# A change to a kernel

A Trainium2 kernel in raw Bass. Each change is traced through the code before it is run; then its result is given, and at the end why.

## The inputs

From the reference program:

~~~python
kernel_name = 'mk_xattn_seq_d4_seqx_r8_91b437'
~~~

The reference program's inputs, by name, type and shape:

~~~text
x: float32 [32, 64, 128]
ctx_1024: float32 [32, 64, 128]
mask_SxS2_ik0: int32 [64, 64]
mask_Bx1x1xS2_if1: int32 [32, 1, 1, 64]
mask_Bx1xSxS2_ff0: float32 [32, 1, 64, 64]
L0_xattn_Wq: float32 [128, 128]
L0_xattn_bq: float32 [128]
L0_xattn_Wk: float32 [128, 128]
L0_xattn_bk: float32 [128]
L0_xattn_Wv: float32 [128, 128]
L0_xattn_bv: float32 [128]
L0_xattn_Wo: float32 [128, 128]
L0_xattn_bo: float32 [128]
L0_xattn_ln_gamma: float32 [128]
L0_xattn_ln_beta: float32 [128]
L1_xattn_self_wq: float32 [128, 128]
L1_xattn_self_bq: float32 [128]
L1_xattn_self_wk: float32 [128, 128]
L1_xattn_self_bk: float32 [128]
L1_xattn_self_wv: float32 [128, 128]
L1_xattn_self_bv: float32 [128]
L1_xattn_self_wo: float32 [128, 128]
L1_xattn_self_bo: float32 [128]
L1_xattn_cross_wq: float32 [128, 128]
L1_xattn_cross_bq: float32 [128]
L1_xattn_cross_wk: float32 [128, 128]
L1_xattn_cross_bk: float32 [128]
L1_xattn_cross_wv: float32 [128, 128]
L1_xattn_cross_bv: float32 [128]
L1_xattn_cross_wo: float32 [128, 128]
L1_xattn_cross_bo: float32 [128]
L1_xattn_ff_w1: float32 [128, 512]
L1_xattn_ff_b1: float32 [512]
L1_xattn_ff_w2: float32 [512, 128]
L1_xattn_ff_b2: float32 [128]
L1_xattn_n1_g: float32 [128]
L1_xattn_n1_b: float32 [128]
L1_xattn_n2_g: float32 [128]
L1_xattn_n2_b: float32 [128]
L1_xattn_n3_g: float32 [128]
L1_xattn_n3_b: float32 [128]
L2_xattn_Wt: float32 [128, 128]
L2_xattn_bt: float32 [128]
L2_xattn_Wv: float32 [128, 128]
L2_xattn_bv: float32 [128]
L2_xattn_Wg: float32 [128, 256]
L2_xattn_bg: float32 [128]
L2_xattn_gamma: float32 [128]
L2_xattn_beta: float32 [128]
L3_xattn_ln1_w: float32 [128]
L3_xattn_ln2_w: float32 [128]
L3_xattn_Wq: float32 [128, 1024]
L3_xattn_Wk: float32 [128, 256]
L3_xattn_Wv: float32 [128, 256]
L3_xattn_Wo: float32 [1024, 128]
L3_xattn_Wgate: float32 [128, 512]
L3_xattn_Wup: float32 [128, 512]
L3_xattn_Wdown: float32 [512, 128]
~~~

## The kernel

This version passes the check below. Parts that the changes do not touch are left out, as marked.

~~~python
from contextlib import ExitStack
import numpy as np
import concourse.bass as bass
from concourse import mybir
F32 = mybir.dt.float32
BF16 = mybir.dt.bfloat16
I32 = mybir.dt.int32
ALU = mybir.AluOpType
ACT = mybir.ActivationFunctionType
AX = mybir.AxisListType
B, S, D = 32, 64, 128
H, DH = 16, 8
GB = 4
GT = GB * S
NG = B // GB
NT = B * S // 128
TG = GT // 128
NPH = 3
NP = H // 2
FF = 512
FT = FF // 128
NKV, HD3 = 4, 64
NQ3 = H // 2
# ... lines 24 to 26 left out
CV = {n: i for i, n in enumerate(
    ["g0", "b0"] + [f"{k}{p}" for p in range(NPH) for k in ("bq", "bk", "bv")] + [f"b1_{i}" for i in range(FT)]
    + ["bt", "bvis", "bg", "ln1", "ln2"] + [f"hm{c}" for c in range(4)])}
RV = {n: i for i, n in enumerate(["bo0", "bo1", "bo2", "b2", "g1", "be1", "g2", "be2", "g3", "be3", "g4", "be4"])}
C_ID, C_E2, C_E1, C_SA, C_SB, C_S2, C_ROPEQ, C_COS, C_SIN, C_END = 0, 128, 256, 384, 512, 640, 768, 896, 960, 1024
# ... lines 32 to 39 stand in the diff
    c[p, C_ID + p] = 1.0
    for col in range(128):
        c[p % S == col % S, C_E2 + col] = 1.0
        c[(p < S) & (p % S == col % S), C_E1 + col] = 1.0
        c[p % 32 == col % S, C_SA + col] = 1.0
        c[p % 32 == col % S - 32, C_SB + col] = 1.0
        c[p % 32 == col // S, C_S2 + col] = 1.0
    inv = (np.float32(1.0) / np.float32(10000.0) ** (np.arange(0, HD3, 2, dtype=np.float32) / np.float32(HD3)))
    ang = np.arange(S, dtype=np.float32)[:, None] * inv[None, :].astype(np.float32)
# ... lines 49 to 55 stand in the diff
def build(nc, dr, out):
    with ExitStack() as ctx:
        def sb(name, shape, dt=F32):
            return ctx.enter_context(nc.sbuf_tensor(name, shape, dt))
        def sem(name):
# ... lines 61 to 75 stand in the diff
        a3_t = late[:, :].rearrange("p (a n q) -> p a n q", a=2, n=8)
        m3 = late[:, 0:B * S].rearrange("p (b k) -> p b k", b=B)
        mcross = late[:, B * S:B * S + NT * S].bitcast(I32).rearrange("p (n k) -> p n k", k=S)
        ctx_tok = sb("ctx_tok", [128, NT, D])
        cst = sb("cst", [128, C_END])
        cv = sb("cv", [128, len(CV)])
        rv = sb("rv", [128, len(RV), D])
        idb = sb("idb", [128, NSEL, 128], BF16)
        ones = sb("ones", [128, 128])
        wa = sb("wa", [128, NPH, 4, 128])
# ... lines 86 to 92 stand in the diff
        wg3 = sb("wg3", [128, 2, FF])
        wd3 = sb("wd3", [128, FT, D])
        mself = sb("mself", [128, 2, S], I32)
        bself = sb("bself", [128, 2, S], BF16)
        bcross = sb("bcross", [128, NT, S], BF16)
        m3a = sb("m3a", [128, B, S], BF16)
        m3b = sb("m3b", [128, B, S], BF16)
        neghalf = sb("neghalf", [128, 64])
        qs = sb("qs", [128, 4])
        qg = sb("qg", [128, 4, 4])
# ... lines 103 to 105 left out
        probs_t = sb("probs_t", [128, 2, 512])
# ... lines 107 to 117 left out
        shared = sb("shared", [128, 4096])
# ... lines 119 to 153 left out
        kc = sb("kc", [128, TG, NK3])
        ks = wa[:, :, :, :].rearrange("p a b c -> p (a b c)")[:, FT * GT:FT * GT + TG * NK3]\
# ... lines 156 to 162 left out
        hm = a_tok
        sqm = y[:, 0, :, :]
        ssm = sb("ssm", [128, 2, TG])
        msm = sb("msm", [128, 2, TG])
# ... lines 167 to 200 stand in the diff
        slot = {use: n for n, use in enumerate(order)}
        def filled(what, g):
            return slot[what, g] + 1
        def ring_bank(n):
            return (4, 7)[n % 2] if n < NEARLY else RING3[n % len(RING3)]
        def before(n):
            return max((m for m in range(n) if ring_bank(m) == ring_bank(n)), default=None)
        def bank_of(what, g):
            return ps[:, ring_bank(slot[what, g]), :]
        def released(what, g):
            mine = what in BY_ACT
            return (sm["a_use" if mine else "d_use"],
                    sum((w in BY_ACT) == mine for w, _ in order[:slot[what, g] + 1]))
        NW = NPH * NG
# ... lines 215 to 230 left out
        def _(eng):
            x_v = dr["x_tok"].rearrange("(n p) d -> p n d", p=128)
            wa_v = wa[:, :, :, :].rearrange("p a b c -> p (a b c)")
            eng.dma_start(wa_v[:, 0:4 * 128], dr["wa"][:, 0:4 * 128]).then_inc(sm["ld_w0"], 16)
            eng.dma_start(x_all[:, 0:TG, :], x_v[:, 0:TG, :]).then_inc(sm["ld_x0"], 16)
            eng.dma_start(ctx_t[:, 0:GT], dr["ctx_t"][:, 0:GT]).then_inc(sm["ld_ctx0"], 16)
            eng.dma_start(x_all[:, TG:NT, :], x_v[:, TG:NT, :]).then_inc(sm["ld_x"], 16)
            eng.dma_start(ctx_t[:, GT:], dr["ctx_t"][:, GT:]).then_inc(sm["ld_ctx"], 16)
            eng.dma_start(wa_v[:, 4 * 128:], dr["wa"][:, 4 * 128:]).then_inc(sm["ld_wa"], 16)
            eng.wait_ge(sm["pz"], 2)
            for r in range(RG):
                eng.dma_start(mself[32 * r:32 * r + 32, :, :], dr["mask_self"].rearrange("(s r) k -> r s k", s=2))\
                   .then_inc(sm["ld_m"], 16)
                eng.dma_start(mcross[32 * r:32 * r + 2, :, :], dr["mask_cross"].rearrange("(n b) k -> b n k", b=2))\
                   .then_inc(sm["ld_m"], 16)
            eng.dma_start(w1[:, :], dr["w1"]).then_inc(sm["ld_w"], 16)
            eng.dma_start(w2[:, :, :], dr["w2"].rearrange("(t p) n -> p t n", p=128)).then_inc(sm["ld_w"], 16)
            eng.dma_start(wl2[:, :, :].rearrange("p a b -> p (a b)"), dr["wl2"]).then_inc(sm["ld_w"], 16)
            m3_src = dr["mask_l3"].rearrange("b q k -> q b k")
            for half in range(2):
                eng.dma_start(m3[half * S:(half + 1) * S, :, :], m3_src).then_inc(sm["ld_w3"], 16)
            eng.dma_start(ctx_tok[:, :, :], dr["ctx_tok"].rearrange("(n p) d -> p n d", p=128)).then_inc(sm["ld_w3"], 16)
            for t, n in ((wq3[:, :, :].rearrange("p a b -> p (a b)"), "wq3"),
# ... lines 254 to 257 left out
                eng.dma_start(t, dr[n]).then_inc(sm["ld_w3"], 16)
            o_v = out.rearrange("(n p) d -> p n d", p=128)
            for g in range(NG):
                eng.wait_ge(*released("md", g))
# ... lines 262 to 265 left out
        LD_M = 16 * 2 * RG
        @block.tensor
        def _(pe):
# ... lines 269 to 275 stand in the diff
                ph, g = divmod(w, NG)
                if ph == 0:
                    pe.wait_ge(sm["ln0"], g + 1)
                elif ph == 1:
# ... lines 280 to 284 left out
                src = xn_all if ph == 0 else x_all
# ... lines 286 to 291 left out
            def project_qk(w):
                ph = w // NG
                pe.wait_ge(sm["act_in"], w + 1)
                if w == 0:
                    pe.wait_ge(sm["quant"], 1)
                    pe.wait_ge(sm["ld_ctx0"], 16)
                elif w == 1:
                    pe.wait_ge(sm["ld_ctx"], 16)
                elif w == NG:
                    pe.wait_ge(sm["ld_wa"], 16)
                mm(A[:, 0:GT], wa[:, ph, 0, :], in_t[:, w % 2, :], start=True, stop=True)
                mm(A[:, GT:2 * GT], wa[:, ph, 1, :], kv_src(w), start=True, stop=True).then_inc(sm["pe_qk"], 1)
# ... lines 304 to 310 left out
            def scores(w):
# ... lines 312 to 320 left out
                rows = [slice(32 * r, 32 * r + 32) for r in range(RG)]
# ... lines 322 to 333 left out
                for t in range(TG):
                    for b2 in range(2):
                        cols = slice((TG * t + b2) * S, (TG * t + b2) * S + S)
                        for r in range(RG):
                            ins = mm(ps[b2 * S:b2 * S + S, S_BANK[r], t * 256:t * 256 + 256], q_t[rows[r], w % 2, cols],
                                     r_op[rows[r], w % 2, :, cols], start=(ph == 0 and t == 0), stop=False,
                                     skip_group_check=True)
# ... lines 341 to 346 left out
            def transpose_probs(w, r):
# ... lines 348 to 351 left out
                bank = ring_of("p", w, r)
# ... lines 353 to 377 left out
            def out_features(w):
                pe.wait_ge(sm["dve_atok"], w + 1)
                pe.wait_ge(*ring_released("f", w, 0))
                bank = ring_of("f", w, 0)
# ... lines 382 to 435 left out
            def mlp_up(g):
# ... lines 437 to 439 left out
                for i in range(FT):
                    bank = ((0, 1), (2, 5))[g % 2][i // 2]
# ... lines 442 to 445 left out
            def mlp_down(g):
# ... lines 447 to 449 left out
                for t in range(TG):
                    for i in range(FT):
                        ins = mm(ps[:, A_BANK, t * 128:t * 128 + 128], h_t[:, g % 2, i, t * 128:t * 128 + 128],
                                 w2[:, i, :], start=(i == 0), stop=(i == FT - 1), skip_group_check=True)
                ins.then_inc(sm["f_o"], 1)
            def part_in(what, g):
                if what == "in":
                    pe.wait_ge(sm["h_n"], g + 1)
                    src = [hn[:, g % 2, i, :] for i in range(4)]
# ... lines 459 to 467 stand in the diff
                else:
                    pe.wait_ge(sm["g_f"], g + 1)
                    src = [fus[:, g % 2, i * 128:i * 128 + 128] for i in range(TG)]
                bank = bank_of(what, g)
                for i, a in enumerate(src):
# ... lines 473 to 485 stand in the diff
                return ins
            def part_out(g):
                pe.wait_ge(sm["pv3e"], GB * (g + 1))
                for t in range(TG):
                    for i in range(8):
                        ins = mm(bank_of("out", g)[:, t * 128:t * 128 + 128], a3_t[:, g % 2, i, t * 128:t * 128 + 128],
                                 wo3[:, i, :], start=(i == 0), stop=(i == 7), skip_group_check=True)
                return ins
            def part_text(g):
                pe.wait_ge(*released("l_in", g))
                return mm(bank_of("l_text", g)[:, 0:GT], wl2[:, 0, :], xl_t[:, g % 2, :], start=True, stop=True)
            def part_gate(g):
                pe.wait_ge(*released("l_text", g))
                bank = bank_of("l_gate", g)
# ... lines 500 to 504 left out
            def part_gate_up(g, j, i):
                if (j, i) == (0, 0):
                    pe.wait_ge(*released("m_in", g))
# ... lines 508 to 512 left out
            def part_down(g):
                pe.wait_ge(*released("mu1", g))
# ... lines 515 to 519 left out
            def fill(what, g):
                n = slot[what, g]
                if before(n) is not None:
                    pe.wait_ge(*released(*order[before(n)]))
                elif n == 1:
# ... lines 525 to 531 stand in the diff
                elif what in ("k", "v"):
                    ins = part_kv(what, g)
                elif what == "out":
                    ins = part_out(g)
                elif what == "l_text":
                    ins = part_text(g)
                elif what == "l_gate":
                    ins = part_gate(g)
                elif what == "md":
                    ins = part_down(g)
# ... lines 542 to 565 stand in the diff
                if t >= 1:
                    pe.wait_ge(sm["t3e"], t)
                for c in range(4):
# ... lines 569 to 599 stand in the diff
            mm(ps[:, 0, 0:B], wl2[:, 1, :], vmean[:, :], start=True, stop=True).then_inc(sm["v_pe"], 1)
            pe.wait_ge(sm["v_evac"], 1)
            mm(ps[:, 1, 0:B], wl2[:, 3, :], vp[:, :], start=True, stop=True).then_inc(sm["v_pe"], 1)
            pe.wait_ge(sm["v_evac"], 2)
# ... lines 604 to 614 left out
            pe.wait_ge(sm["ld_w3"], LD_W3)
# ... lines 616 to 619 left out
        def _(act):
            A_ = nc.scalar.activation
            act.dma_start(cst[:, :], dr["cst"]).then_inc(sm["ld_small"], 16)
            act.dma_start(cv[:, :], dr["cv"]).then_inc(sm["ld_small"], 16)
            act.dma_start(rv[:, :, :].rearrange("p a b -> p (a b)"), dr["rv"].partition_broadcast(128))\
               .then_inc(sm["ld_rv"], 16)
            act.wait_ge(sm["ld_small"], 32)
            A_(idb[:, :, :].rearrange("p a b -> p (a b)"), cst[:, 0:128 * NSEL], ACT.Copy).then_inc(sm["cst_bf"], 1)
# ... lines 628 to 635 left out
            def evac_q(w):
# ... lines 637 to 639 left out
                A_(q_t[:, w % 2, :], A[:, 0:GT], ACT.Identity, bias=col(f"bq{w // NG}")).then_inc(sm["act_q"], 1)
            def exps(w, r):
# ... lines 642 to 645 left out
                A_(p3[:, n % 3, :], ps[:, S_BANK[r], :], ACT.Exp, scale=SC8).then_inc(sm["act_exp"], 1)
            def evac_pt(w, r):
                act.wait_ge(sm["pe_pt"], RG * w + r + 1)
                if w >= 2:
                    act.wait_ge(sm["pe_pv"], w - 1)
                A_(pt[:, w % 2, r, :], ring_of("p", w, r), ACT.Copy).then_inc(sm["act_pt"], 1)
            def evac_ot(w):
                act.wait_ge(sm["pe_pv"], w + 1)
                if w >= 2:
                    act.wait_ge(sm["pe_ot"], w - 1)
                A_(o_t[:, w % 2, :], N, ACT.Copy).then_inc(sm["act_ot"], 1)
# ... lines 657 to 702 left out
            def l2_tanh(g):
# ... lines 704 to 706 left out
                A_(gate[:, g % 2, :], gp[:, g % 2, :], ACT.Tanh, bias=bgh[:, :], scale=0.5).then_inc(sm["g_sig"], 1)
            def sq3(g):
                if g >= 2:
                    act.wait_ge(sm["h_n"], g - 1)
                act.wait_ge(sm["g_x"], g + 1)
                for i in range(4):
                    src = x_all[:, TG * g + i, :] if i < 2 else ctx_tok[:, TG * g + i - 2, :]
                    n = 4 * g + i
                    if n >= 2:
                        act.wait_ge(sm["h_sq"], n - 1)
                    A_(sq[:, i % 2, :], src, ACT.Square, accum_out=ss3[:, g % 2, i:i + 1]).then_inc(sm["h_sq"], 1)
            def m_sq(g):
                act.wait_ge(*released("out", g))
                if g >= 2:
                    act.wait_ge(sm["m_n"], g - 1)
                for i in range(TG):
# ... lines 723 to 725 left out
                    A_(sqm[:, i % 2, :], x_all[:, n, :], ACT.Square, accum_out=ssm[:, g % 2, i:i + 1]).then_inc(sm["m_sq"], 1)
            def rms(g):
                gs = g % 2
                act.wait_ge(sm["h_r"], g + 1)
                if g >= 2:
                    act.wait_ge(sm["p_use"], filled("in", g - 2))
                for i in range(4):
                    src = x_all[:, TG * g + i, :] if i < 2 else ctx_tok[:, TG * g + i - 2, :]
                    ins = A_(hn[:, gs, i, :], src, ACT.Copy, scale=rs3[:, gs, i:i + 1])
                ins.then_inc(sm["h_n"], 1)
            def m_rms(g):
                act.wait_ge(sm["m_r"], g + 1)
                if g >= 2:
                    act.wait_ge(sm["p_use"], filled("m_in", g - 2))
# ... lines 740 to 742 left out
            def read(what, g):
                bank = bank_of(what, g)
                gs = g % 2
                act.wait_ge(sm["p_use"], filled(what, g))
# ... lines 747 to 754 left out
                elif what == "l_text":
                    ins = A_(tp_t[:, gs, :], bank[:, 0:GT], ACT.Identity, bias=col("bt"))
                elif what == "l_gate":
                    if g >= 2:
                        act.wait_ge(sm["g_gp"], g - 1)
                    ins = A_(agp[:, gs, :], bank, ACT.Copy)
                elif what == "l_back":
# ... lines 762 to 777 stand in the diff
                A_(th[i], bank_of(f"mg{i}", g), ACT.Tanh, scale=0.5).then_inc(sm["m_th"], 1)
            def exps3(t):
                act.wait_ge(sm["s3x"], t + 1)
# ... lines 781 to 793 stand in the diff
                uses = step(r, u)
                if 0 <= t < B:
                    exps3(t)
                if u == 0 and 0 <= r - 2 < NG:
                    m_sq(r - 2)
                for n in range(7):
                    if ("m_in", r - 2) in uses and n == min(2, uses.index(("m_in", r - 2))):
                        m_rms(r - 2)
                    if n < len(uses):
# ... lines 803 to 805 left out
                        elif what in BY_ACT:
                            read(what, g)
                    if n == 0 and u == 2 and 0 <= r + 3 < NG:
                        l2_exp(r + 3)
                    if n == 1 and u == 3 and 0 <= r + 3 < NG:
# ... lines 811 to 818 stand in the diff
                    rms(r + 2)
            act.wait_ge(sm["v_sum"], 1)
            A_(vmean[:, :], vpool[:, :], ACT.Copy, scale=1.0 / S).then_inc(sm["v_mean"], 1)
            act.wait_ge(sm["v_pe"], 1)
            A_(vp[:, :], ps[:, 0, 0:B], ACT.Identity, bias=col("bvis")).then_inc(sm["v_evac"], 1)
            act.wait_ge(sm["v_pe"], 2)
            A_(gv[:, :], ps[:, 1, 0:B], ACT.Copy).then_inc(sm["v_evac"], 1)
            f_in(0)
            for g in range(NG):
                if g >= 2:
                    act.wait_ge(sm["f_o"], g - 1)
                for i in range(FT):
                    bank = ((0, 1), (2, 5))[g % 2][i // 2]
                    if i % 2 == 0:
                        act.wait_ge(sm["f_h"], 2 * g + i // 2 + 1)
                    ins = A_(h_t[:, g % 2, i, :], ps[:, bank, (i % 2) * GT:(i % 2) * GT + GT], ACT.Gelu, bias=col(f"b1_{i}"))
                    if i % 2:
                        ins.then_inc(sm["f_g"], 1)
                if g + 1 < NG:
                    f_in(g + 1)
                for early in EARLY.get(g, ()):
# ... lines 840 to 846 stand in the diff
        @block.vector
        def _(dve):
            V = nc.vector
            V.memset(ones[:, :], 1.0).then_inc(sm["ones_set"], 1)
            dve.wait_ge(sm["ld_w0"], 16)
# ... lines 852 to 858 stand in the diff
                V.tensor_scalar(*args).then_inc(sm["q_gam"], 1)
                n += 1
                dve.wait_ge(sm["q_gam"], n)
            pos, neg = probs_t[:, 0, :], probs_t[:, 1, :]
# ... lines 863 to 867 left out
            ins.then_inc(sm["q_gc"], 1)
            dve.wait_ge(sm["q_gc"], 1)
            V.tensor_tensor(pos, pos, neg, ALU.subtract).then_inc(sm["q_gc"], 1)
            dve.wait_ge(sm["q_gc"], 2)
            V.tensor_tensor(pos, pos, w, ALU.subtract).then_inc(sm["q_gc"], 1)
            dve.wait_ge(sm["q_gc"], 3)
            V.tensor_tensor(w, w, pos, ALU.add).then_inc(sm["quant"], 1)
            def ln0(g):
                dve.wait_ge(sm["ld_x" if g else "ld_x0"], 16)
# ... lines 877 to 884 left out
                V.tensor_scalar(veps[:, g % 2, :], mv[:, g % 2, :, 1], LN_EPS, None, ALU.add).then_inc(sm["ln0_ve"], 1)
            def masks():
                dve.wait_ge(sm["ld_m"], LD_M)
                V.tensor_scalar(bself[:, :, :], mself[:, :, :], 0.0, MASKED, ALU.is_equal, ALU.mult)
                V.tensor_scalar(bcross[:, :, :], mcross[:, :, :], 0.0, MASKED, ALU.is_equal, ALU.mult).then_inc(sm["m_bias"], 1)
# ... lines 890 to 895 left out
            def evac_v(w):
                dve.wait_ge(sm["pe_v"], w + 1)
                if w == 0:
                    dve.wait_ge(sm["pz"], 5)
                if w >= 3:
                    dve.wait_ge(sm["pe_pv"], w - 2)
                for j in range(2):
                    for b2 in range(2):
                        src = A[b2 * S:b2 * S + S, 0:GT].rearrange("p (m j d) -> p j m d", j=2, d=DH)[:, j]
                        dst = v_bd[j * S:j * S + S, w % 3, b2 * 16:b2 * 16 + 16, j * DH:j * DH + DH]
# ... lines 906 to 926 left out
            def layer_norm(src, n, s, gs, st=st, mv=mv, veps=veps):
# ... lines 928 to 933 left out
                V.tensor_scalar(veps[:, gs, :], mv[:, gs, :, 1], LN_EPS, None, ALU.add).then_inc(sm[s + "ve"], 1)
            def residual(w):
# ... lines 936 to 939 left out
                src = N[:, 0:GT].rearrange("p (t d) -> p t d", d=D)
# ... lines 941 to 947 left out
                V.tensor_tensor(y[:, ws, :, :], src, resb[:, ws, :, :], ALU.add).then_inc(sm["dve_y"], 1)
# ... lines 949 to 951 left out
            def split_mask(step):
                if step == 0:
                    dve.wait_ge(sm["ld_w3"], LD_W3)
                    V.tensor_copy(m3a[:, :, :], m3[:, :, :]).then_inc(sm["m3_split"], 1)
                    dve.wait_ge(sm["m3_split"], 1)
                    V.tensor_tensor(m3[:, :, :], m3[:, :, :], m3a[:, :, :], ALU.subtract).then_inc(sm["m3_split"], 1)
                elif step == 1:
                    dve.wait_ge(sm["m3_split"], 2)
                    V.tensor_copy(m3b[:, :, :], m3[:, :, :]).then_inc(sm["m3_split"], 1)
                    dve.wait_ge(sm["m3_split"], 3)
                    V.tensor_copy(m3a[S:128, :, :], m3b[S:128, :, :]).then_inc(sm["m3_split"], 1)
                elif step == 2:
                    dve.wait_ge(sm["m3_split"], 4)
                    V.tensor_tensor(m3b[:, :, :], m3[:, :, :], m3b[:, :, :], ALU.subtract).then_inc(sm["m3_split"], 1)
            ln0(0)
            ln0(1)
            dve.wait_ge(sm["ld_small"], 32)
# ... lines 969 to 972 left out
            for w in range(NW + 2):
# ... lines 974 to 989 left out
                if w == 2:
                    dve.wait_ge(sm["ld_ctx0"], 16)
                    dve.wait_ge(sm["ld_ctx"], 16)
                    V.tensor_reduce(vpool[:, :], ctx_t[:, :].rearrange("p (b k) -> p b k", k=S), AX.X, ALU.add)\
                        .then_inc(sm["v_sum"], 1)
                if w == 4:
# ... lines 996 to 1004 stand in the diff
                dve.wait_ge(*released("l_gate", g))
                V.tensor_reduce(agm[:, gs, :], agp[:, gs, GT:2 * GT].rearrange("p (b k) -> p b k", k=S), AX.X, ALU.max)\
                    .then_inc(sm["g_max"], 1)
                dve.wait_ge(sm["g_max"], g + 1)
                V.tensor_scalar(agm2[:, gs, :], agm[:, gs, :], -2.0, None, ALU.mult).then_inc(sm["g_max2"], 1)
            def l2_gate(g):
# ... lines 1011 to 1015 left out
                V.tensor_tensor(vpr[:, gs, :], exr[:, gs, :], vph[:, g * GB:g * GB + GB], ALU.mult).then_inc(sm["g_sc"], 1)
# ... lines 1017 to 1023 left out
            def l2_fuse(g):
                gs = g % 2
                dve.wait_ge(sm["g_sig"], g + 1)
                V.scalar_tensor_tensor(wvis[:, gs, :], gate[:, gs, :], 1.0, ex[:, gs, :, :].rearrange("p b k -> p (b k)"),
                                       ALU.add, ALU.mult).then_inc(sm["g_w"], 1)
                dve.wait_ge(sm["g_w"], g + 1)
                if g >= 2:
                    dve.wait_ge(sm["p_use"], filled("l_back", g - 2))
# ... lines 1032 to 1035 left out
            def l2_stats(g):
                dve.wait_ge(*released("l_back", g))
# ... lines 1038 to 1047 left out
            def rms_mean(g):
                dve.wait_ge(sm["h_sq"], 4 * g + 4)
                V.tensor_scalar(ms3[:, g % 2, :], ss3[:, g % 2, :], 1.0 / D, RMS_EPS, ALU.mult, ALU.add)\
                    .then_inc(sm["h_ms"], 1)
            def m_rms_mean(g):
                dve.wait_ge(sm["m_sq"], TG * g + TG)
# ... lines 1054 to 1069 stand in the diff
                kcv = kc[:, :, :].rearrange("p t (n d) -> p (t n) d", d=HD3)
                ksv = ks[:, :, :].rearrange("p t (n d) -> p (t n) d", d=HD3)
                n = TG * NKV
                V.tensor_tensor(kcv, k, cst[:, C_COS:C_COS + HD3].unsqueeze(1).to_broadcast([128, n, HD3]), ALU.mult)
                for j in range(2):
                    tab = cst[:, C_SIN + j * half:C_SIN + j * half + half].unsqueeze(1).to_broadcast([128, n, half])
                    ins = V.tensor_tensor(ksv[:, :, j * half:j * half + half], k[:, :, (1 - j) * half:(2 - j) * half], tab,
                                          ALU.mult)
# ... lines 1078 to 1083 stand in the diff
                return V.tensor_tensor(xs, bank_of(what, g)[:, 0:GT].rearrange("p (t d) -> p t d", d=D), xs, ALU.add)
            def read_gate(g, i):
                dve.wait_ge(sm["m_th"], 2 * g + i + 1)
                return V.scalar_tensor_tensor(th[i], th[i], 1.0, bank_of(f"mg{i}", g), ALU.add, ALU.mult)
            def read_up(g, i):
                dve.wait_ge(*released(f"mg{i}", g))
                return V.scalar_tensor_tensor(h3[:, 2 * i:2 * i + 2, :].rearrange("p n q -> p (n q)"), th[i], 0.5,
                                              bank_of(f"mu{i}", g), ALU.mult, ALU.mult)
            def read(what, g):
                dve.wait_ge(sm["p_use"], filled(what, g))
# ... lines 1094 to 1099 left out
                elif what[1] == "g":
                    ins = read_gate(g, int(what[2]))
                else:
                    ins = read_up(g, int(what[2]))
# ... lines 1104 to 1114 stand in the diff
                dve.wait_ge(sm["s3m"], t + 1)
                V.tensor_tensor(p3[:, t % 3, :].rearrange("p (a k) -> p a k", k=S), bank,
                                mx3[:, t % 3, :].unsqueeze(2).to_broadcast([128, NP, S]), ALU.subtract)\
                    .then_inc(sm["s3x"], 1)
            def sum3(t):
                dve.wait_ge(sm["s3e"], t + 1)
                V.tensor_reduce(sm3[:, t % 3, :], p3[:, t % 3, :].rearrange("p (a k) -> p a k", k=S), AX.X, ALU.add)\
                    .then_inc(sm["s3s"], 1)
                dve.wait_ge(sm["s3s"], t + 1)
                V.reciprocal(rc3[:, t % 3, :], sm3[:, t % 3, :]).then_inc(sm["s3r"], 1)
            def batch_step(r, u):
                t = GB * r + u
                uses = step(r, u)
# ... lines 1128 to 1150 left out
            V.tensor_scalar(bgh[:, :], col("bg"), 0.5, None, ALU.mult).then_inc(sm["v_half"], 1)
            dve.wait_ge(sm["v_half"], 1)
            for g in range(NG):
# ... lines 1154 to 1160 left out
                V.tensor_tensor(y[:, gs, :, :], ps[:, A_BANK, 0:GT].rearrange("p (t d) -> p t d", d=D),
                                resb[:, gs, :, :], ALU.add).then_inc(sm["f_y"], 1)
# ... lines 1163 to 1170 left out
        def _(pool):
            P = nc.gpsimd
            def rsqrt(dst, src, n, done):
                P.tensor_tensor(dst, src, neghalf[:, 0:n], ALU.pow).then_inc(done, 1)
            P.memset(neghalf[:, :], -0.5).then_inc(sm["pz"], 1)
            P.memset(mcross[:, :, :], 0).then_inc(sm["pz"], 1)
            P.memset(v_bd[:, :, :, :], 0.0).then_inc(sm["pz"], 1)
            pool.wait_ge(sm["pz"], 3)
# ... lines 1179 to 1216 left out
            def mask_k(w):
# ... lines 1218 to 1220 left out
                P.tensor_tensor(r_op[:, w % 2, :, :], k_t[:, w % 2, :].unsqueeze(1).to_broadcast([128, 4, GT]),
                                head_masks.unsqueeze(2).to_broadcast([128, 4, GT]), ALU.mult).then_inc(sm["pool_k"], 1)
            ln0_r(0)
            ln0_r(1)
            pool.wait_ge(sm["ld_small"], 32)
# ... lines 1226 to 1228 left out
            pool.wait_ge(sm["ld_rv"], 16)
# ... lines 1230 to 1241 left out
            def f_res(g):
                pool.wait_ge(sm["pool_x"], NG + g + 1)
                if g < 2:
                    pool.wait_ge(sm["dve_y"], NW - 1 + g)
# ... lines 1246 to 1249 left out
            def probs3(t):
                pool.wait_ge(sm["s3r"], t + 1)
                if t >= 2:
                    pool.wait_ge(sm["t3"], t - 1)
                P.tensor_tensor(probs[:, t % 2, :].rearrange("p (a k) -> p a k", k=S),
                                p3[:, t % 3, :].rearrange("p (a k) -> p a k", k=S),
                                rc3[:, t % 3, :].unsqueeze(2).to_broadcast([128, NP, S]), ALU.mult)\
                    .then_inc(sm["s3n"], 1)
            def batch_step(r, u):
                t = GB * r + u
                if u == 3 and 0 <= r + 2 < NG:
                    pool.wait_ge(sm["h_ms"], r + 3)
# ... lines 1262 to 1280 left out
            for r in ROUNDS[2:]:
                for u in range(GB):
                    batch_step(r, u)
_OUT = (B, S, D)
def kernel(**inputs):
    import concourse.bacc as bacc
# ... lines 1287 to 1294 stand in the diff
        return a.reshape(t, 128, -1).transpose(1, 0, 2).reshape(128, -1)
    L1 = "L1_xattn_"
    wa = [i("L0_xattn_Wq").T, i("L0_xattn_Wk").T, i("L0_xattn_Wv").T, i("L0_xattn_Wo").T]
    cols = [i("L0_xattn_ln_gamma"), i("L0_xattn_ln_beta"), i("L0_xattn_bq"), i("L0_xattn_bk"),
            i("L0_xattn_bv")]
    for k in ("self", "cross"):
        wa += [i(f"{L1}{k}_wq"), i(f"{L1}{k}_wk"), i(f"{L1}{k}_wv"), i(f"{L1}{k}_wo")]
        cols += [i(f"{L1}{k}_bq"), i(f"{L1}{k}_bk"), i(f"{L1}{k}_bv")]
    cols += [*i(L1 + "ff_b1").reshape(FT, 128), i("L2_xattn_bt"), i("L2_xattn_bv"), i("L2_xattn_bg"),
             i("L3_xattn_ln1_w"), i("L3_xattn_ln2_w")]
    cols += [(np.arange(128) // DH % 4 == c).astype(np.float32) for c in range(4)]
    rows = [i(n) for n in ("L0_xattn_bo", L1 + "self_bo", L1 + "cross_bo", L1 + "ff_b2", L1 + "n1_g", L1 + "n1_b",
# ... lines 1307 to 1313 stand in the diff
        "x_tok": i("x").reshape(B * S, D), "ctx_tok": ctx, "ctx_t": ctx.T,
        "cst": constants(), "cv": np.stack(cols, 1), "rv": np.stack(rows).reshape(1, -1),
        "wa": np.concatenate(wa, 1), "w1": i(L1 + "ff_w1"), "w2": i(L1 + "ff_w2"),
        "wl2": np.concatenate([i("L2_xattn_Wt").T, i("L2_xattn_Wv").T, wg[:, :D].T, wg[:, D:].T], 1),
        "wq3": wq3.reshape(D, -1), "wk3": wk, "wv3": i("L3_xattn_Wv"), "wo3": p_first(wo3, 8),
# ... lines 1319 to 1330 left out
~~~

## The check

Each version is built for the chip and then run in the instruction-level simulator with its race detector on. The run must end, and the outputs must be finite and agree with the reference within bounds. A version can fail by a data race, a semaphore race, a deadlock, NaN or inf, wrong values, a read of memory that it has not written, or a refusal by the build. The simulator fills memory that was never written with NaN and refuses most reads of bytes that still belong to an earlier tile. The race detector takes semaphore waits and drains, with what follows from them, as order. Queue order serves between TensorE's matmuls and transposes, except in the row-tile case below; on another engine it does not order a compute instruction's write after an earlier compute instruction's read, whatever the distance. It also counts as data races, when nothing orders them, two engines on one PSUM bank and 32-partition quadrant, reads included; two matmuls from different row tiles of one tiling mode into one bank and quadrant; and two Pool instructions in which different Q7 cores both read or both write the same 16 partitions, the cores being counted from each operand's start partition. A wait on an engine's compute instruction covers its earlier compute instructions. Most reads of SBUF or PSUM bytes last written under another tensor's name are refused, padding included.

## Change 1, to the kernel above

~~~diff
--- before.py
+++ after.py
@@ -32,8 +32,8 @@
 NSEL = 6
 NK3 = NKV * HD3
 RG = 4
-S_BANK, PT_BANK, A_BANK, N_BANK, PV_BANK, FIN_BANK = (0, 1, 2, 3), (4, 5), 6, 7, 5, 3
-S3_BANK, PT3_BANK, RING3 = (0, 1), 3, (6, 7, 4, 2)
+S_BANK, PT_BANK, A_BANK, N_BANK, SUM_BANK, FIN_BANK = (0, 1, 2, 3), (4, 5), 6, 7, 5, 3
+S3_BANK, PT3_BANK, PV3_BANK, RING3 = (0, 1), 3, (5, 2), (6, 7, 4)
 def constants():
     c = np.zeros((128, C_END), np.float32)
     p = np.arange(128)
@@ -49,7 +49,7 @@
     ang = np.concatenate([ang, ang], -1)
     cos, sin = np.cos(ang).T.astype(np.float32), np.sin(ang).T.astype(np.float32)
     sin = np.concatenate([-sin[:HD3 // 2], sin[HD3 // 2:]], 0)
-    c[:, C_ROPEQ:C_ROPEQ + 2 * S] = np.tile(np.concatenate([cos, sin], 1), (2, 1)) * np.float32(HD3 ** -0.5)
+    c[:, C_ROPEQ:C_ROPEQ + 2 * S] = np.tile(np.concatenate([cos, -sin], 1), (2, 1)) * np.float32(HD3 ** -0.5)
     c[:, C_COS:C_COS + HD3] = np.concatenate([cos.T, cos.T], 0)
     c[:, C_SIN:C_SIN + HD3] = np.concatenate([sin.T, sin.T], 0)
     return c
@@ -61,15 +61,15 @@
             return ctx.enter_context(nc.semaphore(name))
         x_all = sb("x_all", [128, NT, D])
         wide = sb("wide", [128, 2 * GB * H * S])
-        q3 = wide[:, 0:4096].rearrange("p (a b m q) -> p a b m q", a=2, b=GB, m=NQ3)
-        k3 = wide[:, 4096:6144].rearrange("p (a b n k) -> p a b n k", a=2, b=GB, n=NKV)
-        qc = wide[:, 6144:7168].rearrange("p (a c b q) -> p a c b q", a=2, c=2, b=GB)
+        q3 = wide[:, 0:4096].rearrange("p (c m q) -> p c m q", c=2, m=NQ3)
+        k3 = wide[:, 4096:6144].rearrange("p (g c a k) -> p g c a k", g=2, c=2, a=2)
+        kcs = wide[:, 6144:6656].rearrange("p (t n) -> p t n", t=TG)
         xn_all = wide[:, 0:NT * D].rearrange("p (n d) -> p n d", d=D)
         ctx_t = wide[:, 2048:4096]
         r_op = wide[:, 4096:6144].rearrange("p (a c k) -> p a c k", a=2, c=4)
         k_t = wide[:, 6144:6656].rearrange("p (a k) -> p a k", a=2)
         blocks = sb("blocks", [128, 3584])
-        v3 = blocks[:, 0:2048].rearrange("p (a b n d) -> p a b n d", a=2, b=GB, n=2)
+        v3 = blocks[:, 0:1024].rearrange("p (g t n) -> p g t n", g=2, t=TG)
         v_bd = blocks[:, 0:3072].rearrange("p (a b d) -> p a b d", a=3, b=GB * NP)
         q_t = blocks[:, 3072:3584].rearrange("p (a q) -> p a q", a=2)
         late = sb("late", [128, 2 * 8 * GT])
@@ -86,7 +86,7 @@
         w1 = sb("w1", [128, FF])
         w2 = sb("w2", [128, FT, D])
         wl2 = sb("wl2", [128, 4, D])
-        wq3 = sb("wq3", [128, H, 128])
+        wq3 = sb("wq3", [128, NQ3, 128])
         wk3 = sb("wk3", [128, NK3])
         wv3 = sb("wv3", [128, NKV * HD3])
         wo3 = sb("wo3", [128, 8, D])
@@ -167,34 +167,34 @@
         rsm = sb("rsm", [128, 2, TG])
         ps = ctx.enter_context(nc.psum_tensor("ps", [128, 8, 512], F32))
         ident = cst[:, C_ID:C_ID + 128]
-        A, N, PV = ps[:, A_BANK, :], ps[:, N_BANK, :], ps[:, PV_BANK, :]
+        A, N, QSUM = ps[:, A_BANK, :], ps[:, N_BANK, :], ps[:, SUM_BANK, :]
         def col(name):
             i = CV[name]
             return cv[:, i:i + 1]
         head_masks = cv[:, CV["hm0"]:CV["hm0"] + 4]
         def row(name, n=TG):
             return rv[:, RV[name], :].unsqueeze(1).to_broadcast([128, n, D])
-        names = """ld_x0 ld_x ld_small ld_rv ld_w0 ld_wa ld_ctx0 ld_ctx ld_w ld_m ld_w3 cst_bf quant q_sum q_abs q_gam q_gc ones_set vz pz
+        names = """ld_x0 ld_x ld_small ld_rv ld_w0 ld_wa ld_ctx0 ld_ctx ld_w ld_m ld_w3 cst_bf quant q_sum q_abs q_gam q_gc ones_set pz
             ln0_mv ln0_ve ln0_r ln0 m_bias m3_split
             pe_in act_in pe_qk act_q dve_k pool_k pe_v dve_v pe_s dve_max pe_sm act_exp pe_pt act_pt pe_pv act_ot
             pe_ot dve_rc dve_atok pe_at act_at pe_o pool_res dve_y dve_st dve_mv dve_ve pool_r pool_yn pool_yg pool_x
             f_in f_ine f_h f_g f_o f_y f_st f_mv f_ve f_r f_yn f_yg f_x f_res
             v_sum v_mean v_pe v_evac v_half g_max g_max2 g_exp g_er g_sc g_gp g_sig g_w g_f
             g_st g_mv g_ve g_r g_yn g_yg g_x
-            h_sq h_ms h_r h_n p_use d_use a_use d_kr d_q s3 s3m s3x s3e s3s s3r s3n t3 t3e pv3 pv3e
+            h_sq h_ms h_r h_n p_use d_use a_use d_kr d_ks s3 s3m s3x s3e s3s s3r s3n t3 t3e pv3 pv3e
             m_sq m_ms m_r m_n m_th st_out""".split()
         sm = {n: sem(n) for n in names}
         block = ctx.enter_context(nc.Block())
         STEPS = (
-            (("l_in", 3), ("md", -3), ("in", 1), ("l_text", 3), ("q0", 1), ("l_back", 2), ("q1", 1)),
-            (("k", 1), ("q2", 1), ("q3", 1), ("l_gate", 3), ("q4", 1), ("m_in", -2)),
-            (("mg0", -2), ("mu0", -2), ("q5", 1), ("kt", 1), ("q6", 1)),
-            (("q7", 1), ("mg1", -2), ("mu1", -2), ("v", 1), ("out", -1)),
+            (("l_in", 3), ("md", -3), ("in", 1), ("l_text", 3), ("l_back", 2)),
+            (("k", 1), ("l_gate", 3), ("v", 0), ("m_in", -2)),
+            (("mg0", -2), ("mu0", -2), ("q0", 1), ("q1", 1), ("kt", 1)),
+            (("ks", 1), ("q2", 1), ("q3", 1), ("mg1", -2), ("mu1", -2), ("out", -1)),
         )
         ROUNDS = range(-3, NG + 3)
         EARLY = {2: ((-3, 0),), 3: ((-3, 1),), 4: ((-3, 2),), 5: ((-3, 3),), 6: ((-2, 0),), 7: ((-2, 1),), 8: ((-2, 2), (-2, 3))}
         NEARLY = 7
-        BY_ACT = ("in", "l_in", "l_text", "l_gate", "l_back", "kt", "v", "m_in")
+        BY_ACT = ("in", "l_in", "l_text", "l_gate", "l_back", "kt", "ks", "v", "m_in")
         def step(r, u):
             return [(what, r + d) for what, d in STEPS[u] if 0 <= r + d < NG]
         order = [use for r in ROUNDS for u in range(GB) for use in step(r, u)]
@@ -269,7 +269,7 @@
             mm = nc.tensor.matmul
             pe.wait_ge(sm["ones_set"], 1)
             pe.wait_ge(sm["q_abs"], 1)
-            mm(PV[:, 0:4], ones[:, :], qs[:, :], start=True, stop=True).then_inc(sm["q_sum"], 1)
+            mm(QSUM[:, 0:4], ones[:, :], qs[:, :], start=True, stop=True).then_inc(sm["q_sum"], 1)
             pe.wait_ge(sm["ld_small"], 32)
             pe.wait_ge(sm["cst_bf"], 1)
             def transposes_in(w):
@@ -459,9 +459,12 @@
                 elif what == "m_in":
                     pe.wait_ge(sm["m_n"], g + 1)
                     src = [hm[:, g % 2, i, :] for i in range(TG)]
-                elif what == "kt":
-                    pe.wait_ge(sm["d_kr"], g + 1)
-                    src = [kc[:, i, a * 128:a * 128 + 128] for a in range(2) for i in range(TG)]
+                elif what in ("kt", "ks"):
+                    if what == "kt":
+                        pe.wait_ge(sm["d_kr"], g + 1)
+                    else:
+                        pe.wait_ge(sm["d_ks"], 2 * g + 2)
+                    src = [(kc if what == "kt" else kcs)[:, i, a * 128:a * 128 + 128] for a in range(2) for i in range(TG)]
                 elif what == "l_in":
                     pe.wait_ge(sm["f_x"], g + 1)
                     src = [x_all[:, TG * g + i, :] for i in range(TG)]
@@ -473,13 +476,13 @@
                     ins = nc.tensor.transpose(bank[:, i * 128:i * 128 + 128], a, ident)
                 return ins
             def part_q(g, i):
-                if i == 0:
-                    pe.wait_ge(*released("in", g))
                 for j in range(2):
                     ins = mm(bank_of(f"q{i}", g)[:, j * GT:j * GT + GT], wq3[:, 2 * i + j, :], hn_t[:, g % 2, 0:GT],
                              start=True, stop=True, skip_group_check=True)
                 return ins
             def part_kv(what, g):
+                if what == "k":
+                    pe.wait_ge(*released("in", g))
                 for i in range(TG):
                     ins = mm(bank_of(what, g)[:, i * NK3:i * NK3 + NK3], hn_t[:, g % 2, GT + i * 128:GT + i * 128 + 128],
                              (wk3 if what == "k" else wv3)[:, :], start=True, stop=True, skip_group_check=True)
@@ -525,7 +528,7 @@
                     pe.wait_ge(sm["dve_y"], NW)
                 elif n >= NEARLY:
                     pe.wait_ge(sm["f_y"], NG)
-                if what in ("in", "m_in", "kt", "l_in", "l_back"):
+                if what in ("in", "m_in", "kt", "ks", "l_in", "l_back"):
                     ins = part_in(what, g)
                 elif what[0] == "q":
                     ins = part_q(g, int(what[1]))
@@ -542,24 +545,30 @@
                 else:
                     ins = part_gate_up(g, "gu".index(what[1]), int(what[2]))
                 ins.then_inc(sm["p_use"], 1)
-            def scores3(t):
-                g, u = divmod(t, GB)
+            def scores3(n):
+                g, u = divmod(n, TG)
                 gs = g % 2
-                bank = ps[:, S3_BANK[t % 2], :]
                 if u == 0:
-                    pe.wait_ge(sm["d_q"], NQ3 * (g + 1))
-                    pe.wait_ge(*released("kt", g))
-                if t >= 2:
-                    pe.wait_ge(sm["s3x"], t - 1)
-                mm(bank, idb[:, 1, :], m3a[:, t, :].unsqueeze(1).to_broadcast([128, NP, S]),
-                   start=True, stop=False, skip_group_check=True)
-                mm(bank, idb[:, 2, :], m3b[:, t, :].unsqueeze(1).to_broadcast([128, NP, S]),
-                   start=False, stop=False, skip_group_check=True)
-                for a in range(2):
-                    for m in range(4):
-                        h, c = (m % 2) * S, (2 * a + m // 2) * 128
-                        ins = mm(bank[h:h + S, c:c + 128], q3[:, gs, u, 4 * a + m, :],
-                                 k3[:, gs, u, 2 * a:2 * a + 2, :], start=False, stop=True, skip_group_check=True)
+                    pe.wait_ge(*released("q3", g))
+                    pe.wait_ge(*released("ks", g))
+                if n >= 1:
+                    pe.wait_ge(sm["s3x"], 2 * n)
+                toks = [slice((2 * u + b) * S, (2 * u + b) * S + S) for b in range(2)]
+                for j in range(2):
+                    for e, m in enumerate((m3a, m3b)):
+                        mm(ps[:, S3_BANK[j], :], idb[:, 1 + e, :],
+                           m[:, 2 * n:2 * n + 2, :].unsqueeze(1).to_broadcast([128, 4, 2, S]),
+                           start=(e == 0), stop=False, skip_group_check=True)
+                for c in range(2):
+                    for a in range(2):
+                        for i in range(2):
+                            for b in range(2):
+                                cols = slice(((2 * a + i) * 2 + b) * S, ((2 * a + i) * 2 + b) * S + S)
+                                for h in range(2):
+                                    for j in range(2):
+                                        rows = slice(j * S, j * S + S)
+                                        ins = mm(ps[h * S:h * S + S, S3_BANK[j], cols], q3[rows, c, 4 * a + 2 * i + h, toks[b]],
+                                                 k3[rows, gs, c, a, toks[b]], start=False, stop=True, skip_group_check=True)
                 ins.then_inc(sm["s3"], 1)
             def transpose3(t):
                 pe.wait_ge(sm["s3n"], t + 1)
@@ -569,31 +578,33 @@
                     ins = nc.tensor.transpose(ps[:, PT3_BANK, c * 128:c * 128 + 128],
                                               probs[:, t % 2, c * 128:c * 128 + 128], ident)
                 ins.then_inc(sm["t3"], 1)
-            def values3(t):
-                g, u = divmod(t, GB)
-                pe.wait_ge(sm["t3e"], t + 1)
+            def values3(n):
+                g, u = divmod(n, TG)
+                pe.wait_ge(sm["t3e"], 2 * n + 2)
                 if u == 0:
                     pe.wait_ge(*released("v", g))
-                if t >= 1:
-                    pe.wait_ge(sm["pv3e"], t)
+                if n >= 1:
+                    pe.wait_ge(sm["pv3e"], 2 * n)
                 for a in range(2):
-                    ins = mm(PV[:, a * 256:a * 256 + 256], v3[:, g % 2, u, a, :],
-                             probs_t[:, t % 2, a * 256:a * 256 + 256], start=True, stop=True, skip_group_check=True)
+                    for j in range(2):
+                        for b in range(2):
+                            rows = slice(b * S, b * S + S)
+                            ins = mm(ps[j * S:j * S + S, PV3_BANK[b], a * 256:a * 256 + 256],
+                                     v3[rows, g % 2, u, (2 * a + j) * HD3:(2 * a + j) * HD3 + HD3],
+                                     probs_t[rows, j, a * 256:a * 256 + 256], start=True, stop=True, skip_group_check=True)
                 ins.then_inc(sm["pv3"], 1)
             def batch_step(r, u):
                 t = GB * r + u
                 uses = step(r, u)
-                if 0 <= t < B:
-                    scores3(t)
+                if u % 2 == 0 and 0 <= t < B:
+                    scores3(t // 2)
+                if u % 2 == 0 and 0 <= t - 4 < B:
+                    values3(t // 2 - 2)
                 for use in uses[:2]:
                     fill(*use)
                 if 0 <= t - 2 < B:
                     transpose3(t - 2)
-                for use in uses[2:4]:
-                    fill(*use)
-                if 0 <= t - 3 < B:
-                    values3(t - 3)
-                for use in uses[4:]:
+                for use in uses[2:]:
                     fill(*use)
             pe.wait_ge(sm["ld_w"], 48)
             pe.wait_ge(sm["v_mean"], 1)
@@ -762,16 +773,10 @@
                     if g >= 2:
                         act.wait_ge(sm["g_yn"], g - 1)
                     ins = A_(fused[:, gs, :], bank[:, 0:GT], ACT.Copy)
-                elif what == "kt":
-                    for j in range(2):
-                        ins = A_(k3[j * S:j * S + S, gs, :, j::2, :].rearrange("p b a k -> p a b k"),
-                                 bank[j * S:j * S + S, :].rearrange("p (a b k) -> p a b k", b=GB, k=S), ACT.Copy)
+                elif what in ("kt", "ks"):
+                    ins = A_(k3[:, gs, ("kt", "ks").index(what), :, :].rearrange("p a k -> p (a k)"), bank, ACT.Copy)
                 else:
-                    src = bank.rearrange("p (t a j d) -> p j t a d", t=TG, a=2, j=2)
-                    dst = v3[:, gs, :, :, :].rearrange("p (t i) a (j d) -> p i j t a d", i=2, j=2)
-                    for j in range(2):
-                        for i in range(2):
-                            ins = A_(dst[j * S:j * S + S, i, j], src[i * S:i * S + S, j], ACT.Copy)
+                    ins = A_(v3[:, gs, :, :].rearrange("p t n -> p (t n)"), bank, ACT.Copy)
                 ins.then_inc(sm["a_use"], 1)
             def m_tanh(g, i):
                 act.wait_ge(sm["p_use"], filled(f"mg{i}", g))
@@ -781,13 +786,15 @@
                 A_(p3[:, t % 3, :], p3[:, t % 3, :], ACT.Exp).then_inc(sm["s3e"], 1)
             def evac_t3(t):
                 act.wait_ge(sm["t3"], t + 1)
+                if t >= 2:
+                    act.wait_ge(sm["pv3"], t // 2)
                 A_(probs_t[:, t % 2, :], ps[:, PT3_BANK, :], ACT.Copy).then_inc(sm["t3e"], 1)
             def evac_pv3(t):
                 g, u = divmod(t, GB)
-                act.wait_ge(sm["pv3"], t + 1)
+                act.wait_ge(sm["pv3"], t // 2 + 1)
                 if g >= 2 and u == 0:
                     act.wait_ge(sm["p_use"], filled("out", g - 2))
-                A_(a3_t[:, g % 2, :, u * S:u * S + S], PV.rearrange("p (a q) -> p a q", q=S), ACT.Copy)\
+                A_(a3_t[:, g % 2, :, u * S:u * S + S], ps[:, PV3_BANK[t % 2], :].rearrange("p (a q) -> p a q", q=S), ACT.Copy)\
                     .then_inc(sm["pv3e"], 1)
             def batch_step(r, u):
                 t = GB * r + u
@@ -811,8 +818,8 @@
                         l2_tanh(r + 3)
                     if n == 1 and 0 <= t - 2 < B:
                         evac_t3(t - 2)
-                    if n == 3 and 0 <= t - 3 < B:
-                        evac_pv3(t - 3)
+                    if n in (2, 3) and u % 2 == 0 and 0 <= t - 4 < B:
+                        evac_pv3(t - 4 + n - 2)
                 if u == 2 and 0 <= r + 2 < NG:
                     sq3(r + 2)
                 if u == 3 and 0 <= r + 2 < NG:
@@ -840,7 +847,7 @@
                     batch_step(*early)
             for early in EARLY[NG]:
                 batch_step(*early)
-            act.wait_ge(sm["vz"], 1)
+            act.wait_ge(sm["pe_pv"], NW)
             for r in ROUNDS[2:]:
                 for u in range(GB):
                     batch_step(r, u)
@@ -852,7 +859,7 @@
             V.tensor_reduce(qs[:, :], wa[:, 0, :, :], AX.X, ALU.add, apply_absolute_value=True).then_inc(sm["q_abs"], 1)
             dve.wait_ge(sm["q_sum"], 1)
             n = 0
-            for args in ((qg[:, 0, :], PV[:, 0:4], 1.0 / (D * D), None, ALU.mult),
+            for args in ((qg[:, 0, :], QSUM[:, 0:4], 1.0 / (D * D), None, ALU.mult),
                          (qg[:, 1, :], qg[:, 0, :], Q_EPS, None, ALU.add),
                          (qg[:, 2, :], qg[:, 1, :], 0.5, None, ALU.mult),
                          (qg[:, 3, :], qg[:, 1, :], -0.5, None, ALU.mult)):
@@ -996,9 +1003,6 @@
                     masks()
                 if w >= NG + 2:
                     split_mask(w - NG - 2)
-            dve.wait_ge(sm["pe_pv"], NW)
-            V.memset(v3[:, :, :, :, :], 0.0)
-            V.memset(k3[:, :, :, :, :], 0.0).then_inc(sm["vz"], 1)
             NL = 2 * NG
             def l2_max(g):
                 gs = g % 2
@@ -1054,16 +1058,13 @@
                 V.tensor_scalar(msm[:, g % 2, :], ssm[:, g % 2, :], 1.0 / D, RMS_EPS, ALU.mult, ALU.add)\
                     .then_inc(sm["m_ms"], 1)
             def read_q(g, i):
-                if g >= 2 and i == 0:
-                    dve.wait_ge(sm["s3"], GB * (g - 1))
+                if g >= 1 and i == 0:
+                    dve.wait_ge(sm["s3"], TG * g)
                 tab = cst[:, C_ROPEQ:C_ROPEQ + 2 * S].rearrange("p (c q) -> p c q", c=2).unsqueeze(2)\
-                    .to_broadcast([128, 2, GB, S])
-                return V.tensor_tensor(qc[:, i % 2, :, :, :], bank_of(f"q{i}", g).rearrange("p (c b q) -> p c b q", c=2, b=GB),
-                                       tab, ALU.mult)
-            def sum_q(g, i):
-                dve.wait_ge(*released(f"q{i}", g))
-                V.tensor_tensor(q3[:, g % 2, :, i, :], qc[:, i % 2, 0, :, :], qc[:, i % 2, 1, :, :], ALU.add)\
-                    .then_inc(sm["d_q"], 1)
+                    .to_broadcast([128, 2, 2 * GB, S])
+                return V.tensor_tensor(q3[:, :, 2 * i:2 * i + 2, :].rearrange("p c m (b q) -> p c (m b) q", q=S),
+                                       bank_of(f"q{i}", g).rearrange("p (b q) -> p b q", q=S).unsqueeze(1)
+                                       .to_broadcast([128, 2, 2 * GB, S]), tab, ALU.mult)
             def read_k(g):
                 half = HD3 // 2
                 k = bank_of("k", g).rearrange("p (n d) -> p n d", d=HD3)
@@ -1078,6 +1079,13 @@
                 return ins
             def sum_k(g):
                 dve.wait_ge(*released("k", g))
+                half = HD3 // 2
+                def swapped(a, j):
+                    return a.rearrange("p t (n d) -> p (t n) d", d=HD3)[:, :, (1 - j) * half:(2 - j) * half]
+                for j in range(2):
+                    V.tensor_tensor(kcs.rearrange("p t (n d) -> p (t n) d", d=HD3)[:, :, j * half:j * half + half],
+                                    swapped(kc[:, :, :], j), swapped(ks, j), ALU.add).then_inc(sm["d_ks"], 1)
+                dve.wait_ge(sm["d_ks"], 2 * g + 2)
                 V.tensor_tensor(kc[:, :, :], kc[:, :, :], ks[:, :, :], ALU.add).then_inc(sm["d_kr"], 1)
             def read_x(what, g):
                 xs = x_all[:, TG * g:TG * g + TG, :]
@@ -1104,11 +1112,9 @@
                 ins.then_inc(sm["d_use"], 1)
                 if what == "k":
                     sum_k(g)
-                elif what[0] == "q":
-                    sum_q(g, int(what[1]))
             def smax3(t):
                 bank = ps[:, S3_BANK[t % 2], :].rearrange("p (a k) -> p a k", k=S)
-                dve.wait_ge(sm["s3"], t + 1)
+                dve.wait_ge(sm["s3"], t // 2 + 1)
                 if t >= 3:
                     dve.wait_ge(sm["s3n"], t - 2)
                 V.tensor_reduce(mx3[:, t % 3, :], bank, AX.X, ALU.max).then_inc(sm["s3m"], 1)
@@ -1287,8 +1293,6 @@
     from concourse.bass_utils import run_bass_kernel_spmd as run
     def i(name):
         return np.asarray(inputs[name])
-    def swap(a):
-        return a.reshape(D, -1, 2, HD3 // 2)[:, :, ::-1].reshape(D, -1)
     def pairs(a):
         return a.reshape(D, 2, 2, 4, HD3).transpose(0, 1, 3, 2, 4).reshape(D, NQ3, 2 * HD3)
     def p_first(a, t):
@@ -1307,7 +1311,7 @@
                            L1 + "n2_g", L1 + "n2_b", L1 + "n3_g", L1 + "n3_b", "L2_xattn_gamma", "L2_xattn_beta")]
     wg = i("L2_xattn_Wg")
     wq, wk = i("L3_xattn_Wq"), i("L3_xattn_Wk")
-    wq3 = np.stack([pairs(wq), pairs(swap(wq))], 2)
+    wq3 = pairs(wq)
     wo3 = pairs(i("L3_xattn_Wo").T).transpose(1, 2, 0).reshape(8 * 128, D)
     ctx = i("ctx_1024").reshape(B * S, D)
     arrays = {
~~~

### Trace

1. Hunks in order.
- Banks: PV_BANK becomes SUM_BANK 5, PV3_BANK is (5, 2), RING3 shrinks to (6, 7, 4).
- Constants: second RoPE table for q becomes -sin.
- Aliases: q3 is one 4096-column buffer, k3 is [g, c, a, k], kcs takes 6144:6656, v3 is 0:1024 of `blocks`.
- wq3 has 8 blocks.
- Semaphores: vz and d_q go, d_ks comes. STEPS has q0..q3 and adds "ks"; "v" moves to round g.
- PE: part_in takes ks; part_kv waits for "in"; scores3 and values3 work on batch pairs.
- ACT: plain copies for kt, ks and v; evac_t3 waits pv3; evac_pv3 runs in even steps; the vz wait becomes pe_pv.
- DVE: memsets go, read_q writes q3, sum_k adds kcs, smax3 waits t//2+1.
- Host: swap goes.

2. RoPE algebra. Let s be the signed sine (-sin in the first half, + in the second). The score is sum (q_d cos_d + q_swap(d) s_d) kr_d. Reindexing the second term gives q_d s_swap(d) kr_swap(d), and s_swap(d) = -s_d. Table c=1 is `-sin` after sin was signed, so it is -s. kcs half j is `swapped(kc, j)` + `swapped(ks, j)`, which is kr with the halves exchanged. The two c terms sum to the right score.

3. Sizes. q3: 2·8·256 = 4096. k3: 2·2·2·256 = 2048. kcs: 2·256 = 512. v3: 2·2·256 = 1024. read_q's output is [128, 2, 8, 64], since m stride 256 and b stride 64 merge; the bank broadcast and the table have that shape. One PSUM input and one SBUF input is legal on VectorE.

4. Head layout. `pairs` puts head 8a+4j+r at block m=4a+r, partition half j. kt source columns a*128 give k3[half j, c, a] = KV head 2a+j. scores3 uses q3 block 4a+2i+h, rows j, and k3 rows j. Output is partition h*64+q, bank j, columns ((2a+i)*2+b)*64. The mask operand is [128, 4, 2, 64] in the same (2a+i, b, k) order, its batches being 2n and 2n+1. So "t" = 2n+j now means KV half j of a pair; softmax still runs over 64 keys.

5. Transpose and values. Block 2a+i transposes (h,q)×(b,k), so probs_t[b*64+k, j, (2a+i)*128+h*64+q]. values3 takes v3 rows b of tile u (batch 2u+b), columns (2a+j)*64, and writes partitions j*64+d of PV3_BANK[b], columns a*256+(i,h,q). evac_pv3(t) reads PV3_BANK[t%2], which is the batch t, in m order for wo3. Correct.

6. Do different row tiles meet in a bank? scores3: row tile j writes S3_BANK[j] only. values3: row tile b writes PV3_BANK[b] only. The mask matmuls use the whole array, another tiling mode. The `start=True` mask clears the bank once, then everything accumulates; in values3 each (a, j, b) is a single completed group, so a later clear loses no partial sum. The Trainium skill's PSUM page allows that.

7. S3 bank reuse. scores3(0) has no s3x wait; it waits released q3(0) and ks(0). ACT's part of that is after its Gelu reads of banks 0 and 1. scores3(1) waits s3x 2, the last scores3(15) waits 30: both banks read. DVE reaches s3x 2n by step 2n-1, one step earlier, so no cycle appears.

8. q3 is single buffered: is it overwritten too early? q0(g) is in round g-1, u=2, t=4g-2. PE issues scores3(2g-1) at the start of that very step, before the fill. read_q waits s3 ≥ 2g. For g=1 that is 2, for g=7 it is 14. Closed, and the later i follow on the same queue.

9. k3 and v3 parity. kt(g) and ks(g) are filled in round g-1, after the scores of g-2. v(g) is at t=4g+1; the last values3 of g-2 is n=2g-3 at t=4g-2, earlier in PE order. ACT's p_use wait covers both. values3(2g) at t=4g+4 waits released v(g).

10. kc, ks, kcs. d_ks rises 2 per g; `dve.wait_ge(sm["d_ks"], 2 * g + 2)` precedes the in-place add, so the reads of kc are over. PE ks waits the same count, kt waits d_kr. For reuse, ks(g-1) sits at round g-2 u=3 and k(g) at round g-1 u=1; DVE waits p_use for k(g), which follows both transposes. ks in SBUF is ordered by d_kr, then kt, then p_use.

11. probs_t. evac_t3(2) waits pv3 1: values3(0), issued at step 4 before transpose3(2). values3(0) needs t3e 2, given at steps 2 and 3. At t'=30, pv3 15 is values3(14), issued at step 32, the same step as evac_t3(30). It needs t3e 30, from step 31. No cycle.

12. PV banks. values3(n) waits pv3e 2n, reached by ACT in step 2n+2 at loop indices 2 and 3; range(7) always visits them. part_out(g) needs pv3e 4g+4, reached at t=4g+6, u=2; out is at u=3. The last pair has t=34, round 8, inside ROUNDS. The first use of banks 5 and 2 follows t3e, hence ACT's Gelu reads.

13. Ring. The EARLY steps hold l_in0, l_text0, l_gate0, l_in1, l_text1, l_back0, l_gate1: 7 = NEARLY. n=7 takes bank 7 (before 5), n=8 bank 4 (before 6), n=9 bank 6 with f_y NG. After that each fill waits for use n-3: q1 waits mg0, kt waits mu0, out waits q3, m_in waits k. Each of those reads needs only earlier fills; mu0 needs mg0 released and m_th. m_in needs m_rms, put at n = 2, ahead of ACT's read of v. DVE's batch_step order is left out and cannot be checked.

14. The removed memsets and vz. k3 and v3 are now written whole (128 partitions, 512 columns each) before reading, so no zero is needed. ACT's pe_pv NW wait orders PE's reads of r_op and v_bd, and PE had waited for their writers. DVE's lost pe_pv wait: L3 writes to `wide` come after p_use for k(0), which is behind all of layer 1 in PE order; DVE's own vpool read goes via v_sum, v_mean and PE.

15. hn_t: part_q dropped its "in" wait, but k(g), one step earlier in PE order, waits released in(g). v(g) reads parity g while in(g+1) fills the other; in(g+2) is filled after v(g), so ACT's overwrite follows. Any use of removed names would lie in lines left out.

16. Nothing followed leads to a failure. The riskiest access is the single-buffered q3 write, closed by `dve.wait_ge(sm["s3"], TG * g)` with scores3 issued before q0 in that step. The remaining risk is the left-out batch_step code and the shorter ring. The forecast is a pass.

Verdict before the run: it passes the check (chance of passing: 85 in 100).

### Result

The version passed the check. It also gave the right result on a Trainium2 chip.

## Why change 1 passed

A near version failed with a data race:

~~~text
RaceCondition: Single-core race (core 0)
READ(shared) without proper synchronization with prior op WRITE(shared) which is Activation instruction #564, but this READ is only synchronized with Activation instructions through #560.
Prior Instruction I-6683 : ACT Activation wait:S[p_use]>=107 out=[dt.float32@shared_set+3072:[[4096, 128], [1, 512]]] in=[dt.float32@ps_set+3584:[[4096, 128], [1, 512]], 0, dt.float32@cv_set+18:[[24, 128], [1, 1]], 0] func=ActivationFunctionType.Copy  update:S[a_use]++1
[cut]
~~~

From that version to this one:

~~~diff
--- before.py
+++ after.py
@@ -477,6 +477,4 @@
                 return ins
             def part_q(g, i):
-                if i == 0:
-                    pe.wait_ge(*released("in", g))
                 for j in range(2):
                     ins = mm(bank_of(f"q{i}", g)[:, j * GT:j * GT + GT], wq3[:, 2 * i + j, :], hn_t[:, g % 2, 0:GT],
@@ -484,4 +482,6 @@
                 return ins
             def part_kv(what, g):
+                if what == "k":
+                    pe.wait_ge(*released("in", g))
                 for i in range(TG):
                     ins = mm(bank_of(what, g)[:, i * NK3:i * NK3 + NK3], hn_t[:, g % 2, GT + i * 128:GT + i * 128 + 128],
~~~

The easiest place to break is the first PE read of `hn_t` in each group. With the new `STEPS`, `("k", 1)` stands in the second step and `("q0", 1)` in the third, so `part_kv("k", g)` reads `hn_t` before any `part_q` does. The passing version puts `pe.wait_ge(*released("in", g))` under `if what == "k":`. PE issues its queue in order, so that wait also covers q0 to q3 and `v`, which come later.

The near version held the wait in `part_q` under `if i == 0:`, one step too late. Its message shows the unordered write: an Activation waiting `p_use` >= 107, output of 512 columns at `shared_set+3072`, input `ps_set+3584`, which is bank 7, and `cv_set+18`. By the printed `CV` list column 18 is `ln1`, and slot 106 gives `RING3[106 % 3]` = 7. This fits ACT's evacuation of "in" into `hn_t`. The reader is likely a k matmul; the message does not print it. It was ordered only through Activation #560, while the write is #564.

The rule comes from the check and the message: a read on one engine needs a semaphore wait that covers the other engine's write. The Trainium skill's architecture page states likewise that engines synchronize only through semaphores.

The trace in hindsight. Step 15 decided it: "k(g), one step earlier in PE order, waits released in(g)". Its recount holds: k is at u = 1 and q0 at u = 2 of the same round. Step 16 ranked the q3 write as riskiest; the near run shows the `hn_t` wait was an equally real danger, with q3 untested by removal (not run). Steps 7 and 13 leaned on DVE's `batch_step`, which is left out, and step 14 on PE waits that are left out. The pass settles the open doubt over the three-bank ring and that unseen order under this check, and the chip run gave the right result.

To carry over. When a schedule is reordered so that another consumer comes first, check that the wait for the shared operand stands before the new first reader on that engine, not before the old one.
